# A change to a kernel

A Trainium2 kernel in raw Bass. Each change is traced through the code before it is run; then its result is given, and at the end why.

## The inputs

The reference program's inputs, by name, type and shape:

~~~text
L0_attn_x: float32 [8, 512, 128]
L0_attn_w_in: float32 [128, 512]
L0_attn_conv_w: float32 [256, 1, 4]
L0_attn_conv_b: float32 [256]
L0_attn_w_B: float32 [256, 16]
L0_attn_w_C: float32 [16, 256]
L0_attn_w_out: float32 [256, 128]
L0_ffn_W1: float32 [8, 128, 512]
L0_ffn_b1: float32 [8, 512]
L0_ffn_W2: float32 [8, 512, 128]
L0_ffn_b2: float32 [8, 128]
L0_ffn_gate_W: float32 [128, 8]
L0_ffn_shared_W: float32 [128, 128]
L0_ffn_shared_b: float32 [128]
L0_ffn_gamma: float32 [128]
L0_ffn_beta: float32 [128]
L1_attn_w_attn: float32 [128, 2056]
L1_attn_w_proj: float32 [1024, 128]
L1_attn_ln_w: float32 [64]
L1_ffn_router_w: float32 [8, 128]
L1_ffn_w1: float32 [8, 128, 512]
L1_ffn_b1: float32 [8, 512]
L1_ffn_w2: float32 [8, 512, 128]
L1_ffn_b2: float32 [8, 128]
~~~

## The kernel

This version passes the check below. Parts that the changes do not touch are left out, as marked.

~~~python
from contextlib import ExitStack
import concourse.bass as bass
from concourse import mybir
import numpy as np
F32 = mybir.dt.float32
BF16 = mybir.dt.bfloat16
I32 = mybir.dt.int32
ALU = mybir.AluOpType
ACT = mybir.ActivationFunctionType
AX = mybir.AxisListType
P = 128
B, S, D = 8, 512, 128
N = B * S
NT = N // P
TB = S // P
E = 8
H = 512
HC = H // P
TOP_K = 2
# ... lines 20 to 32 left out
KV, HD, RATIO = 8, 64, 2
# ... lines 34 to 37 left out
SCORE_SCALE = 2.0 ** 40
# ... lines 39 to 46 left out
class Counter:
    LEAD = 4
    def __init__(self, sem):
        self.sem = sem
    def wait(self, engine, count):
        engine.wait_ge(self.sem, count + self.LEAD)
    def by(self, instruction):
        instruction.then_inc(self.sem, 1)
class Chain:
    def __init__(self, engine, sem):
        self.engine, self.sem, self.n = engine, sem, 0
    def __call__(self, instruction):
        self.n += 1
        instruction.then_inc(self.sem, 1)
        self.engine.wait_ge(self.sem, self.n)
    def in_loop(self, instruction, trip, step, steps):
        instruction.then_inc(self.sem, 1)
        self.engine.wait_ge(self.sem, trip * steps + (self.n + step + 1))
    def loop_done(self, trips, steps):
        self.n += trips * steps
def flat(ap):
    return ap.rearrange("p a n -> p (a n)")
class Net:
    def __init__(self, nc, ctx, dram):
        self.nc, self.dram = nc, dram
        self.ctx = ctx
        self.counting = []
        sb = self.sbuf
        self.x = sb("stream", [P, NT, D])
        self.ident = sb("ident", [P, P])
        self.mean = sb("mean", [P, NT])
        self.rstd = sb("rstd", [P, NT])
        self.stats = sb("stats", [P, NT, 6])
        self.ln_tmp = sb("ln_tmp", [P, 4, NT])
        self.eps = sb("eps", [P, 1])
        self.gathered = [self.sem(f"gathered{u}", ctx) for u in range(RING)]
        self.scattered = [self.sem(f"scattered{u}", ctx) for u in range(RING)]
        self.laps = 0
        self.xn_rows = nc.dram_tensor("xn_rows", (N, D), F32, kind="Internal").ap()
        self.y_rows = nc.dram_tensor("y_rows", (TOP_K * N, D), F32, kind="Internal").ap()
# ... lines 87 to 90 left out
    def sem(self, name, ctx):
        if not any(ctx is c for c, _ in self.counting):
            numbers = []
            self.counting.append((ctx, numbers))
            ctx.callback(self.zero, numbers)
        handle = ctx.enter_context(self.nc.semaphore(name))
        [numbers for c, numbers in self.counting if c is ctx][0].append(handle.num)
        return handle
    def counters(self, names, prefix, ctx):
        found = {n: Counter(self.sem(f"{prefix}_{n}", ctx)) for n in names.split()}
        with self.nc.Block() as block:
            @block.sync
            def _(sp):
                for c in found.values():
                    sp.sem_inc(c.sem, Counter.LEAD)
        return found
    def zero(self, numbers):
        self.counting.pop()
        with self.nc.Block() as block:
            @block.sync
            def _(sp):
                left = sorted(numbers)
                while left:
                    n = next((k for k in range(len(left)) if left[k] != left[0] + k), len(left))
                    sp.sem_clear(range(left[0], left[0] + n))
                    left = left[n:]
def load_inputs(net, ctx):
    nc = net.nc
    loaded, made = net.sem("x_loaded", ctx), net.sem("ident_made", ctx)
    zeros = net.sbuf("zeros", [P, TOP_K * N // (RING * P), D], F32, ctx)
    with nc.Block() as block:
        @block.sync
        def _(sp):
            sp.dma_start(net.x[:, :, :], net.dram["x"].rearrange("(t p) d -> p t d", p=P)).then_inc(loaded, 16)
            sp.wait_ge(loaded, 16)
        @block.gpsimd
        def _(pool):
            pool.memset(net.eps[:, :], LN_EPS)
            pool.memset(net.ident[:, :], 0.0).then_inc(made, 1)
            pool.wait_ge(made, 1)
            pool.affine_select(out=net.ident[:, :], in_=net.ident[:, :], compare_op=ALU.not_equal, fill=1.0,
                               base=0, pattern=[[-1, P]], channel_multiplier=1).then_inc(made, 1)
            pool.memset(zeros[:, :, :], 0.0).then_inc(made, 1)
            pool.wait_ge(made, 3)
            parts = net.y_rows.rearrange("(u p r) d -> u p r d", u=RING, p=P)
            for u in range(RING):
# ... lines 137 to 143 stand in the diff
        var_ready = net.sem(f"{name}_var_ready", ctx)
        std_ready = net.sem(f"{name}_std_ready", ctx)
        var, std, diff, half = (net.ln_tmp[:, k, :] for k in range(4))
        with nc.Block() as block:
# ... lines 148 to 157 stand in the diff
                link(dve.tensor_tensor(diff, even, odd, ALU.subtract))
                link(dve.tensor_tensor(diff, diff, diff, ALU.mult))
                link(dve.tensor_tensor(var, net.stats[:, :, 2], net.stats[:, :, 5], ALU.add))
                link(dve.tensor_scalar(diff, diff, 0.25, None, ALU.mult))
                dve.scalar_tensor_tensor(out=var, in0=var, scalar=1.0 / D, in1=diff,
                                         op0=ALU.mult, op1=ALU.add).then_inc(var_ready, 1)
                dve.wait_ge(std_ready, 1)
                dve.reciprocal(net.rstd[:, :], std).then_inc(step, 1)
            @block.scalar
            def _(act):
                act.wait_ge(var_ready, 1)
                act.activation(std, var, ACT.Sqrt, bias=net.eps[:, 0:1]).then_inc(std_ready, 1)
def mixture(net, name, layer, experts):
    nc, dram = net.nc, net.dram
    two = layer == 0
    choices = TOP_K if two else 1
    tiles = SLOT_TILES_L0 if two else SLOT_TILES_L1
    cols = choices * NT
    rw = D + E if two else E
    pre = f"l{layer}"
    layer_norm_stats(net, name, net.x)
    with ExitStack() as ctx:
        sb = lambda n, s, d=F32: net.sbuf(f"{name}_{n}", s, d, ctx)
# ... lines 181 to 194 stand in the diff
        for u in range(2):
            ahead(k * 2 + (u + 1), 1 - u)
            behind(k * 2 + u, u)
    ahead(steps - 1, 1)
    behind(steps - 2, 0)
    behind(steps - 1, 1)
def meet_tokens(net, name, width, met, weights, bias, sources, store=False, kept=None):
    nc, dram = net.nc, net.dram
    steps = NT // TB
    with ExitStack() as ctx:
        xn = [net.sbuf(f"{name}_xn{u}", [P, TB, D], F32, ctx) for u in range(2)]
# ... lines 206 to 208 left out
        w_loaded = net.sem(f"{name}_w_loaded", ctx)
        stored = net.sem(f"{name}_xn_stored", ctx)
        c = net.counters("xn_ready xn_turned xn_free xt_ready met met_kept", name, ctx)
        with nc.Block() as block:
            @block.scalar
            def _(act):
                act.dma_start(weights[:, :], dram[sources[0]]).then_inc(w_loaded, 16)
                if bias is not None:
                    act.dma_start(bias[:, :], dram[sources[1]]).then_inc(w_loaded, 16)
                def copy(n, u):
                    c["xn_turned"].wait(act, n + 1)
                    c["met"].wait(act, n - 1)
                    c["xt_ready"].by(act.activation(xt[u][:, :], t_ps[u][:, :], ACT.Copy))
                pipelined(act, copy, lambda n, u: None, steps)
            @block.vector
            def _(dve):
                def normalise(n, u):
                    if store:
                        c["xn_free"].wait(dve, n - 1)
                    c["xn_turned"].wait(dve, n - 1)
                    for t in range(TB):
                        at = n * TB + t
# ... lines 231 to 234 left out
                def keep(n, u):
                    c["met"].wait(dve, n + 1)
# ... lines 237 to 242 left out
                dve.wait_ge(w_loaded, 32 if bias is not None else 16)
                pipelined(dve, normalise, keep, steps)
            @block.tensor
            def _(pe):
                def turn(n, u):
                    c["xn_ready"].wait(pe, n + 1)
                    c["xt_ready"].wait(pe, n - 1)
                    for t in range(TB):
                        last = pe.transpose(t_ps[u][:, t * P:(t + 1) * P], xn[u][:, t, :], net.ident[:, :])
                    c["xn_turned"].by(last)
                def meet(n, u):
                    c["xt_ready"].wait(pe, n + 1)
                    c["met_kept"].wait(pe, n - 1)
                    for t in range(TB):
                        last = pe.matmul(m_ps[u][:, t // 2, (t % 2) * width:(t % 2 + 1) * width],
                                         xt[u][:, t * P:(t + 1) * P], weights[:, :],
                                         start=True, stop=True, skip_group_check=True)
                    c["met"].by(last)
                pe.wait_ge(w_loaded, 32 if bias is not None else 16)
                pipelined(pe, turn, meet, steps)
            if store:
                @block.sync
                def _(sp):
                    rows = net.xn_rows.rearrange("(n t p) d -> n p t d", t=TB, p=P)
                    with sp.Fori(0, steps // 2) as k:
                        for u in range(2):
                            n = k * 2 + u
                            c["xn_ready"].wait(sp, n + 1)
                            sp.dma_start(rows[bass.ds(n, 1)].rearrange("a p t d -> (a p) t d"), xn[u][:, :, :]
# ... lines 272 to 281 stand in the diff
        before = sb("before", [P, P])
        ones = sb("ones", [P, P])
        preference = sb("preference", [P, E])
        column = sb("column", [P, P])
        token_id = sb("token_id", [P, cols])
        not_first = sb("not_first", [P, E, NT])
        big = sb("big", [P, NT, E])
        prob = sb("prob", [P, NT, E])
        pick = [sb(f"pick{c}", [P, NT, E]) for c in range(2)]
        chosen = sb("chosen", [P, NT, E])
        best = [sb(f"best{c}", [P, NT]) for c in range(2)]
        row = sb("row", [P, NT])
        by_expert = sb("by_expert", [P, E, NT])
        so_far = sb("so_far", [P, E, NT])
        rank = sb("rank", [P, NT, E])
        counts = sb("counts", [P, 4, E])
        counts_i = sb("counts_i", [P, E], I32)
        slot = sb("slot", [P, choices, NT])
        slot_i = sb("slot_i", [P, 2, cols], I32)
        hi_lo = sb("hi_lo", [P, 2, cols])
        lo_hot = [sb(f"lo_hot{u}", [P, G, P]) for u in range(2)]
        hi_hot = [sb(f"hi_hot{u}", [P, G, tiles]) for u in range(2)]
        ends = sb("ends", [P, tiles, E])
        table = sb("table", [P, 4, tiles])
# ... lines 306 to 311 stand in the diff
            def _(pool):
                link = Chain(pool, made)
                link(pool.memset(ones[:, :], 1.0))
                link(pool.memset(not_first[:, :, :], 1.0))
                link(pool.memset(not_first[:, :, 0:1], 0.0))
                link(pool.affine_select(out=before[:, :], in_=ones[:, :], compare_op=ALU.is_gt, fill=0.0,
                                        base=0, pattern=[[1, P]], channel_multiplier=-1))
                link(pool.iota(column[:, :], [[1, P]], base=0, channel_multiplier=0,
                               allow_small_or_imprecise_dtypes=True))
                link(pool.iota(preference[:, :], [[-1, E]], base=E, channel_multiplier=0,
                               allow_small_or_imprecise_dtypes=True))
                link(pool.iota(token_id[:, :], [[P, cols]], base=1, channel_multiplier=1,
                               allow_small_or_imprecise_dtypes=True))
            @block.scalar
# ... lines 326 to 331 stand in the diff
                pe.wait_ge(chosen_ready, 1)
                hits = chosen[:, :, :].rearrange("p t e -> p (t e)")
                pe.matmul(cnt_ps[:, 0, :], before[:, :], hits, start=True, stop=True)
                pe.matmul(cnt_ps[:, 1, :], ones[:, :], hits, start=True, stop=True,
                          skip_group_check=True).then_inc(counted, 1)
                for r in range(cols // G):
                    pe.wait_ge(hots_ready, r + 1)
                    for g in range(G):
                        last = pe.matmul(tab_ps[:, 0:tiles], lo_hot[r % 2][:, g, :], hi_hot[r % 2][:, g, :],
                                         start=r == 0 and g == 0, stop=r == cols // G - 1 and g == G - 1)
                    last.then_inc(hots_used, 1)
            @block.vector
            def _(dve):
                link = Chain(dve, step)
                dve.wait_ge(made, 7)
                logits = pre_sh[:, :, rw - E:rw]
                over_e = lambda a: a.unsqueeze(2).broadcast_to([P, NT, E])
                link(dve.tensor_reduce(row[:, :], logits, AX.X, ALU.max))
                dve.tensor_tensor(prob[:, :, :], logits, over_e(row[:, :]), ALU.subtract).then_inc(logits_ready, 1)
# ... lines 351 to 368 left out
                dve.sem_inc(chosen_ready, 1)
# ... lines 370 to 393 left out
                if not two:
# ... lines 395 to 397 left out
                    link(dve.tensor_tensor(weight[:, 0, :], weight[:, 1, :], best[0][:, :], ALU.mult))
                    link(dve.tensor_scalar(weight[:, 0, :], weight[:, 0, :], 0.5, None, ALU.mult))
                    link(dve.tensor_scalar(weight[:, 1, :], weight[:, 1, :], -FAR_AWAY, FAR_AWAY, ALU.mult, ALU.add))
                link(dve.tensor_tensor(rank[:, :, :], rank[:, :, :],
                                       counts[:, 3, :].unsqueeze(1).broadcast_to([P, NT, E]), ALU.add))
                for c in range(choices):
                    link(dve.tensor_tensor(big[:, :, :], rank[:, :, :], pick[c][:, :, :], ALU.mult))
                    link(dve.tensor_reduce(slot[:, c, :], big[:, :, :], AX.X, ALU.add))
                if not two:
                    link(dve.tensor_tensor(slot[:, 0, :], slot[:, 0, :], weight[:, 1, :], ALU.add))
                flat_slot = slot[:, :, :].rearrange("p c t -> p (c t)")
                link(dve.tensor_copy(slot_i[:, 0, :], flat_slot))
                link(dve.tensor_scalar(slot_i[:, 1, :], slot_i[:, 0, :], P - 1, None, ALU.bitwise_and))
                link(dve.tensor_scalar(slot_i[:, 0, :], slot_i[:, 0, :], 7, None, ALU.arith_shift_right))
                link(dve.tensor_copy(hi_lo[:, :, :], slot_i[:, :, :]))
# ... lines 413 to 428 stand in the diff
                link(dve.tensor_scalar(tile_expert[:, :], table[0:1, 0, :], float(E - 1), None, ALU.min))
                dve.wait_ge(hots_used, cols // G)
                full = table[:, 1, :]
                link(dve.tensor_scalar(full, tab_ps[:, 0:tiles], 1.0, None, ALU.subtract))
                link(dve.tensor_scalar(table[:, 2, :], full, 0.0, 1.0e6, ALU.is_lt, ALU.mult))
                link(dve.tensor_tensor(back_of[:, :], full, table[:, 2, :], ALU.add))
                link(dve.tensor_scalar(table[:, 2, :], full, float(N), float(-N), ALU.is_ge, ALU.mult))
                link(dve.tensor_tensor(table[:, 3, :], full, table[:, 2, :], ALU.add))
                link(dve.tensor_scalar(row_of[:, :], table[:, 3, :], 0.0, None, ALU.max))
def expert_tiles(net, name, tiles, experts, row_of, back_of, tile_expert):
    nc = net.nc
    R = RING
    trips = tiles // R
    with ExitStack() as ctx:
        sb = lambda n, s, d=F32: net.sbuf(f"{name}_{n}", s, d, ctx)
# ... lines 444 to 456 left out
        passed = net.sem(f"{name}_passed", ctx)
        c = net.counters("row_ix_ready back_ix_ready turned xt_ready w_ready h_ready act_ready y_ready y_kept",
                         f"{name}_e", ctx)
        with nc.Block() as block:
            @block.gpsimd
            def _(pool):
# ... lines 463 to 470 left out
                def until(counter, count):
                    counter.wait(pool, count)
                    pool.sem_inc(passed, 1)
                def until_scattered(lap, u):
                    pool.wait_ge(scattered[u], 16 * lap + scattered_before)
                    pool.sem_inc(passed, 1)
                for u in range(R):
                    c["row_ix_ready"].by(pool.tensor_copy(row_ix[u][:, :], row_of[:, u:u + 1]))
                for u in range(R):
                    c["row_ix_ready"].wait(pool, u + 1)
# ... lines 481 to 503 left out
            def _(dve):
# ... lines 505 to 507 left out
                def keep(lap, j, r):
                    c["y_ready"].wait(dve, j + 1)
# ... lines 510 to 514 left out
                with dve.Fori(0, trips - 1) as k:
                    for r in range(R):
                        j = k * R + r
                        c["y_kept"].wait(dve, j)
                        weights(j + (R - 1), (r + R - 1) % R)
                        keep(k, j, r)
                for j in range(tiles - R, tiles):
                    if j + R - 1 < tiles:
                        c["y_kept"].wait(dve, j)
# ... lines 524 to 526 left out
            def _(act):
                def turn_copy(j, u):
                    c["turned"].wait(act, j + 1)
                    c["h_ready"].wait(act, j - 1)
                    c["xt_ready"].by(act.activation(xg_t[u][:, :], t_ps[u][:, 0:P], ACT.Copy))
                def gelu(j, r):
                    c["h_ready"].wait(act, j + 1)
                    c["y_ready"].wait(act, j - 1)
# ... lines 535 to 551 left out
            def _(pe):
                def turn(lap, j, r):
                    pe.wait_ge(gathered[r], 16 * lap + (16 + gathered_before))
                    c["xt_ready"].wait(pe, j - 1)
                    c["turned"].by(pe.transpose(t_ps[r % 2][:, 0:P], xg[r][:, :], net.ident[:, :]))
                def hidden(j, r):
                    c["xt_ready"].wait(pe, j + 1)
                    c["w_ready"].wait(pe, j + 1)
                    c["act_ready"].wait(pe, j - 1)
# ... lines 561 to 564 left out
                def output(j, r):
                    c["act_ready"].wait(pe, j + 1)
                    c["y_kept"].wait(pe, j - 1)
                    for k in range(HC):
                        last = pe.matmul(y_ps[r % 2][:, 0:D], hid[r % 2][:, k, :],
                                         wb[r][:, W2_AT + k * D:W2_AT + (k + 1) * D], start=k == 0, stop=k == HC - 1)
                    c["y_ready"].by(last)
# ... lines 572 to 574 left out
                with pe.Fori(0, trips - 1) as t:
                    for r in range(R):
                        j = t * R + r
                        turn(t + (r + 2) // R, j + 2, (r + 2) % R)
                        hidden(j + 1, (r + 1) % R)
                        output(j, r)
                for j in range(tiles - R, tiles):
                    if j + 2 < tiles:
                        turn((j + 2) // R, j + 2, (j + 2) % R)
# ... lines 584 to 668 stand in the diff
    with ExitStack() as ctx:
        sb = lambda n, s, d=F32: net.sbuf(f"mb_{n}", s, d, ctx)
        sem = lambda n: net.sem(f"mb_{n}", ctx)
        w_in = sb("w_in", [P, 2 * DI])
        w_out = sb("w_out", [P, IC, D])
# ... lines 674 to 678 left out
        xn = [sb(f"xn{u}", [P, TB, D]) for u in range(2)]
# ... lines 680 to 691 left out
        w_loaded, padded, xn_ready, turned, xt_ready = (sem(n) for n in ("w_loaded", "padded", "xn_ready", "turned", "xt_ready"))
        xz_ready, xp_ready, conv_step, conv_ready, xc_ready = (sem(n) for n in ("xz_ready", "xp_ready", "conv_step", "conv_ready", "xc_ready"))
        gate_ready, u_ready, taken_ready, state_ready = (sem(n) for n in ("gate_ready", "u_ready", "taken_ready", "state_ready"))
        y_ready, gated_ready, o_ready, added = (sem(n) for n in ("y_ready", "gated_ready", "o_ready", "added"))
        loads = [(w_in, "w_in"), (w_out, "w_out"), (w_b, "w_b"), (w_c, "w_c"), (conv_w, "conv_w"), (conv_b, "conv_b")]
        with nc.Block() as block:
            @block.sync
            def _(sp):
                for dst, src in loads:
                    sp.dma_start(dst[:], dram[src]).then_inc(w_loaded, 16)
            @block.gpsimd
            def _(pool):
                for u in range(2):
                    pool.memset(xp[u][:, :, 0:DC - 1], 0.0).then_inc(padded, 1)
                pool.memset(keep[:, :], KEEP).then_inc(padded, 1)
            @block.vector
            def _(dve):
                dve.wait_ge(w_loaded, 16 * len(loads))
                dve.wait_ge(padded, 3)
                with dve.Fori(0, B // 2) as k:
                    for u in range(2):
                        b = k * 2 + u
                        dve.wait_ge(turned, b)
                        for t in range(TB):
                            at = b * TB + t
                            dve.tensor_scalar(xn[u][:, t, :], flat(net.x[:, bass.ds(at, 1), :]),
                                              net.mean[:, bass.ds(at, 1)], net.rstd[:, bass.ds(at, 1)],
                                              ALU.subtract, ALU.mult).then_inc(xn_ready, 1)
# ... lines 720 to 734 left out
                        dve.tensor_tensor_scan(state[u][:, :], keep[:, :], taken[u][:, :], 0.0,
                                               ALU.mult, ALU.add).then_inc(state_ready, 1)
# ... lines 737 to 741 left out
                        rows = net.x[:, bass.ds(b * TB, TB), :]
                        dve.tensor_tensor(rows, rows, y_ps[:, 0, :].rearrange("p (t d) -> p t d", t=TB),
                                          ALU.add).then_inc(added, 1)
            @block.scalar
            def _(act):
                with act.Fori(0, B // 2) as k:
                    for u in range(2):
                        b = k * 2 + u
                        act.wait_ge(turned, b + 1)
                        act.activation(xt[u][:, :], t_ps[:, :], ACT.Copy).then_inc(xt_ready, 1)
                        act.wait_ge(xz_ready, b + 1)
                        act.activation(xp[u][:, :, DC - 1:], z_ps[:, 0:IC, :], ACT.Copy).then_inc(xp_ready, 1)
                        act.activation(gate[u][:, :, :], z_ps[:, IC:, :], ACT.Silu).then_inc(gate_ready, 1)
                        for c in range(IC):
                            act.wait_ge(conv_ready, b * IC + (c + 1))
                            act.activation(xc[u][:, c, :], conv[u][:, c, :], ACT.Silu,
                                           bias=conv_b[:, c:c + 1]).then_inc(xc_ready, 1)
                        act.wait_ge(u_ready, b + 1)
                        act.activation(taken[u][:, :], u_ps[0:DS, :], ACT.Copy, scale=TAKE).then_inc(taken_ready, 1)
            @block.tensor
            def _(pe):
                pe.wait_ge(w_loaded, 16 * len(loads))
                with pe.Fori(0, B // 2) as k:
                    for u in range(2):
# ... lines 766 to 783 left out
                        pe.wait_ge(added, b)
# ... lines 785 to 795 left out
def power_attention(net):
    nc, dram = net.nc, net.dram
    layer_norm_stats(net, "pa", net.x)
    with ExitStack() as ctx:
        sb = lambda n, s, d=F32: net.sbuf(f"pa_{n}", s, d, ctx)
        sem = lambda n: net.sem(f"pa_{n}", ctx)
# ... lines 802 to 846 left out
        m = {n: sem(n) for n in names.split()}
        loads = [(w_g, "w_group"), (w_gate, "w_gate"), (w_proj, "w_proj"), (ln_w, "ln_w"),
                 (rope_c, "rope_c"), (rope_s, "rope_s"), (select, "select")]
        with nc.Block() as block:
            @block.sync
            def _(sp):
                for dst, src in loads:
                    sp.dma_start(dst[:], dram[src]).then_inc(m["w_loaded"], 16)
            @block.gpsimd
            def _(pool):
                link = Chain(pool, m["made"])
                link(pool.memset(one[:, :], 1.0))
                link(pool.memset(score_min[:, :], SCORE_SCALE * SCORE_MIN))
                link(pool.memset(head_eps[:, :], HEAD_EPS))
                for u in range(2):
                    link(pool.memset(v[u][:, :, HD:], 1.0))
                link(pool.memset(mask_b[:, :], 0.0))
                link(pool.affine_select(out=mask_b[:, :], in_=mask_b[:, :], compare_op=ALU.is_ge, fill=MASKED,
                                        base=0, pattern=[[1, P]], channel_multiplier=-1))
            @block.vector
            def _(dve):
                link = Chain(dve, m["prepared"])
                link(dve.tensor_copy(ident_b[:, :], net.ident[:, :]))
                dve.wait_ge(m["w_loaded"], 16 * len(loads))
                values = w_g[:, :, ROPE_W:]
                link(dve.tensor_reduce(v_mean[:, :], values, AX.X, ALU.add))
                link(dve.tensor_scalar(v_mean[:, :], v_mean[:, :], 1.0 / HD, None, ALU.mult))
                link(dve.tensor_tensor(values, values, v_mean[:, :].unsqueeze(2).broadcast_to([P, KV, HD]), ALU.subtract))
                link(dve.tensor_scalar(w_proj[:, :, :], w_proj[:, :, :], ln_w[:, 0:1], None, ALU.mult))
        with nc.Block() as block:
            @block.vector
            def _(dve):
                with dve.Fori(0, B) as b:
# ... lines 880 to 893 left out
                    def largest(g, u):
# ... lines 895 to 897 left out
                        at = lambda i: a[u][:, block_at(i, i):block_at(i, i) + (TB - i) * P]
                        dve.tensor_tensor(top[:, P:], a[u][:, P:S], at(1), ALU.max).then_inc(m["topped_step"], 1)
                        dve.wait_ge(m["topped_step"], 2 * n + 1)
                        dve.tensor_tensor(top[:, 2 * P:], top[:, 2 * P:], at(2), ALU.max).then_inc(m["topped_step"], 1)
                        dve.wait_ge(m["topped_step"], 2 * n + 2)
                        dve.tensor_tensor(top[:, 3 * P:], top[:, 3 * P:], at(3), ALU.max).then_inc(m["topped"], 1)
                    def divide(g, u):
# ... lines 905 to 910 left out
                        dve.scalar_tensor_tensor(out=den[:, :], in0=top_row[:, :], scalar=DEN_EPS, in1=o_view[:, :, HD],
                                                 op0=ALU.mult, op1=ALU.add).then_inc(m["den_step"], 1)
# ... lines 913 to 917 left out
                        dve.tensor_tensor(y[g % 2][:, :, u, :], o_view[:, :, 0:HD],
                                          den[:, :].unsqueeze(2).broadcast_to([P, TB, HD]), ALU.mult).then_inc(m["y_raw"], 1)
                    def sum_squares(g, u):
# ... lines 921 to 923 left out
                        dve.tensor_reduce(sq_sum[:, :, u], y_sq[:, :, :], AX.X, ALU.add).then_inc(m["sq_summed"], 1)
                    for t in range(TB):
                        at = b * TB + t
                        dve.wait_ge(m["x_turned"], b)
                        dve.tensor_scalar(xn[:, t, :], flat(net.x[:, bass.ds(at, 1), :]), net.mean[:, bass.ds(at, 1)],
                                          net.rstd[:, bass.ds(at, 1)], ALU.subtract, ALU.mult).then_inc(m["xn_ready"], 1)
                    dve.wait_ge(m["gate_z"], b + 1)
                    dve.tensor_scalar(gate_x[:, :], g_ps[0:KV, :], GATE_BIAS, None, ALU.add).then_inc(m["gate_x"], 1)
# ... lines 932 to 935 left out
                    dve.scalar_tensor_tensor(out=gate_x[:, :], in0=gate_x[:, :], scalar=0.0, in1=gate_e[:, :],
                                             op0=ALU.min, op1=ALU.subtract).then_inc(m["gate_log"], 1)
                    dve.wait_ge(m["gate_log"], b + 1)
                    dve.tensor_tensor_scan(gate_sum[:, :], one[0:KV, :], gate_x[:, :], 0.0,
                                           ALU.mult, ALU.add).then_inc(m["gate_sum"], 1)
# ... lines 941 to 956 left out
                    rows = net.x[:, bass.ds(b * TB, TB), :]
                    dve.tensor_tensor(rows, rows, g_ps[:, :].rearrange("p (t d) -> p t d", t=TB),
                                      ALU.add).then_inc(m["added"], 1)
            @block.gpsimd
            def _(pool):
                with pool.Fori(0, B) as b:
                    def add_up(g):
# ... lines 964 to 967 left out
                        pool.tensor_tensor(qk[g % 2][:, :, 0:ROPE_W], rope_a[:, :, :], rope_b[:, :, :],
                                           ALU.add).then_inc(m["roped"], 1)
                    def scale(g):
                        pool.wait_ge(m["y_rstd"], b * KV + (g + 1))
                        pool.tensor_tensor(y[g % 2][:, :, :, :].rearrange("p t u d -> p (t u) d"),
                                           y[g % 2][:, :, :, :].rearrange("p t u d -> p (t u) d"),
                                           y_rstd[g % 2][:, :, :].rearrange("p t u -> p (t u)").unsqueeze(2)
                                           .broadcast_to([P, TB * RATIO, HD]), ALU.mult).then_inc(m["y_ready"], 1)
# ... lines 976 to 983 left out
            def _(act):
                with act.Fori(0, B) as b:
                    def square(g, u):
# ... lines 987 to 990 left out
                        act.activation(a[u][:, :], s_ps[:, 0:SCORE_W], ACT.Square, bias=score_min[:, 0:1],
                                       scale=SCORE_SCALE * HD ** -0.5).then_inc(m["squared"], 1)
# ... lines 993 to 996 left out
                    def decay_off(g):
# ... lines 998 to 1000 left out
                        for i in range(TB - 1):
                            at = block_at(i, i + 1)
# ... lines 1003 to 1005 left out
                    def decay_diagonal(g):
                        act.wait_ge(m["masked"], b * KV + (g + 1))
                        for i in range(TB):
                            at = block_at(i, i)
# ... lines 1010 to 1023 left out
                    def inverse_root(g):
                        act.wait_ge(m["sq_summed"], b * (2 * KV) + (2 * g + 2))
                        act.wait_ge(m["y_ready"], b * KV + max(g - 1, 0))
                        act.activation(y_rstd[g % 2][:, :, :], sq_sum[:, :, :], ACT.Ln, bias=head_eps[:, 0:1],
                                       scale=1.0 / HD).then_inc(m["y_ln"], 1)
                        act.wait_ge(m["y_ln"], b * KV + (g + 1))
                        act.activation(y_rstd[g % 2][:, :, :], y_rstd[g % 2][:, :, :], ACT.Exp,
                                       scale=-0.5).then_inc(m["y_rstd"], 1)
# ... lines 1032 to 1063 left out
            def _(pe):
                with pe.Fori(0, B) as b:
# ... lines 1066 to 1095 left out
                    def score(g, u):
# ... lines 1097 to 1099 left out
                        rows = slice(u * HD, (u + 1) * HD)
                        for i in range(TB):
                            at = block_at(i, i)
# ... lines 1103 to 1105 left out
                    def value(g, u):
# ... lines 1107 to 1110 left out
                        for j in range(TB):
                            for i in range(j + 1):
                                at = block_at(i, j)
# ... lines 1114 to 1116 left out
                    def turn_top(g, u, qs, ys):
# ... lines 1118 to 1120 left out
                        for t in range(TB):
                            src = a[u] if t == 0 else top
# ... lines 1123 to 1175 left out
        net = Net(nc, ctx, dram)
# ... lines 1177 to 1182 left out
            def _(sp):
                sp.dma_start(out.rearrange("b (t p) d -> p (b t) d", p=P), net.x[:, :, :]).then_inc(stored, 16)
                sp.wait_ge(stored, 16)
def load_experts(net, name, source, ctx):
    experts = net.sbuf(name, [P, E, EXPERT_W], F32, ctx)
    loaded = net.sem(f"{name}_loaded", ctx)
    with net.nc.Block() as block:
        @block.sync
        def _(sp):
            sp.dma_start(experts[:, :, :], net.dram[source]).then_inc(loaded, 16)
            sp.wait_ge(loaded, 16)
# ... lines 1194 to 1212 left out
def lay_out(i):
# ... lines 1214 to 1221 left out
    def rows(v):
# ... lines 1223 to 1258 left out
~~~

## The check

Each version is built for the chip and then run in the instruction-level simulator with its race detector on. The run must end, and the outputs must be finite and agree with the reference within bounds. A version can fail by a data race, a semaphore race, a deadlock, NaN or inf, wrong values, a read of memory that it has not written, or a refusal by the build. The simulator fills memory that was never written with NaN and refuses most reads of bytes that still belong to an earlier tile. The race detector takes semaphore waits and drains, with what follows from them, as order. Queue order serves between TensorE's matmuls and transposes, except in the row-tile case below; on another engine it does not order a compute instruction's write after an earlier compute instruction's read, whatever the distance. It also counts as data races, when nothing orders them, two engines on one PSUM bank and 32-partition quadrant, reads included; two matmuls from different row tiles of one tiling mode into one bank and quadrant; and two Pool instructions in which different Q7 cores both read or both write the same 16 partitions, the cores being counted from each operand's start partition. A wait on an engine's compute instruction covers its earlier compute instructions. Most reads of SBUF or PSUM bytes last written under another tensor's name are refused, padding included.

## Change 1, to the kernel above

~~~diff
--- before.py
+++ after.py
@@ -137,7 +137,7 @@
                 pool.dma_start(parts[u], zeros[:, :, :]).then_inc(net.scattered[u], 16)
             for u in range(RING):
                 pool.wait_ge(net.scattered[u], 16)
-def layer_norm_stats(net, name, src):
+def layer_norm_stats(net, name, src=None):
     nc = net.nc
     with ExitStack() as ctx:
         step = net.sem(f"{name}_ln_step", ctx)
@@ -148,10 +148,14 @@
             @block.vector
             def _(dve):
                 link = Chain(dve, step)
-                with dve.Fori(0, NT) as t:
-                    dve.bn_stats(flat(net.stats[:, bass.ds(t, 1), :]), flat(src[:, bass.ds(t, 1), :])).then_inc(step, 1)
-                link.loop_done(NT, 1)
-                dve.wait_ge(step, link.n)
+                if src is not None:
+                    with dve.Fori(0, NT // 8) as k:
+                        for u in range(8):
+                            t = bass.ds(k * 8 + u, 1)
+                            last = dve.bn_stats(flat(net.stats[:, t, :]), flat(src[:, t, :]))
+                        last.then_inc(step, 1)
+                    link.loop_done(NT // 8, 1)
+                    dve.wait_ge(step, link.n)
                 even, odd = net.stats[:, :, 1], net.stats[:, :, 4]
                 link(dve.tensor_tensor(half, even, odd, ALU.add))
                 link(dve.tensor_scalar(net.mean[:, :], half, 0.5, None, ALU.mult))
@@ -181,14 +185,15 @@
         shared_w = sb("shared_w", [P, rw])
         shared_b = sb("shared_b", [P, rw])
         pre_sh = sb("pre_sh", [P, NT, rw])
+        mixed = sb("mixed", [P, NT, D]) if two else None
         weight = sb("weight", [P, TOP_K, NT])
         row_of = sb("row_of", [P, tiles], I32)
         back_of = sb("back_of", [P, tiles], I32)
         tile_expert = sb("tile_expert", [1, tiles], I32)
         meet_tokens(net, name, rw, pre_sh, shared_w, shared_b, (f"{pre}_shared_w", f"{pre}_shared_b"), store=True)
-        route(net, name, layer, choices, tiles, cols, rw, pre_sh, weight, row_of, back_of, tile_expert)
+        route(net, name, layer, choices, tiles, cols, rw, pre_sh, mixed, weight, row_of, back_of, tile_expert)
         expert_tiles(net, name, tiles, experts, row_of, back_of, tile_expert)
-        combine(net, name, layer, choices, rw, pre_sh, weight)
+        combine(net, name, layer, choices, mixed, weight)
 def pipelined(engine, ahead, behind, steps):
     ahead(0, 0)
     with engine.Fori(0, steps // 2 - 1) as k:
@@ -272,10 +277,10 @@
                                          ).then_inc(stored, 16)
                             sp.wait_ge(stored, 16 * n + 16)
                             sp.sem_inc(c["xn_free"].sem, 1)
-def route(net, name, layer, choices, tiles, cols, rw, pre_sh, weight, row_of, back_of, tile_expert):
+def route(net, name, layer, choices, tiles, cols, rw, pre_sh, mixed, weight, row_of, back_of, tile_expert):
     nc = net.nc
     two = layer == 0
-    G = 16
+    G = 8
     with ExitStack() as ctx:
         sb = lambda n, s, d=F32: net.sbuf(f"{name}_{n}", s, d, ctx)
         sem = lambda n: net.sem(f"{name}_{n}", ctx)
@@ -306,6 +311,7 @@
         cnt_ps = net.psum(f"{name}_cnt_ps", [P, 2, NT * E], ctx)
         tab_ps = net.psum(f"{name}_tab_ps", [P, 512], ctx)
         made, step, exps_ready, logits_ready = sem("r_made"), sem("r_step"), sem("r_exps"), sem("r_logits")
+        shared_ready = sem("r_shared")
         chosen_ready, counted, hots_ready, hots_used = sem("r_chosen"), sem("r_counted"), sem("r_hots"), sem("r_used")
         with nc.Block() as block:
             @block.gpsimd
@@ -326,6 +332,14 @@
             def _(act):
                 act.wait_ge(logits_ready, 1)
                 act.activation(prob[:, :, :], prob[:, :, :], ACT.Exp).then_inc(exps_ready, 1)
+                if two:
+                    for t in range(0, NT, 8):
+                        last = act.activation(mixed[:, t:t + 8, :], pre_sh[:, t:t + 8, 0:D], ACT.Gelu)
+                    last.then_inc(shared_ready, 1)
+                    act.wait_ge(shared_ready, 1)
+                    for t in range(0, NT, 8):
+                        act.activation(mixed[:, t:t + 8, :], mixed[:, t:t + 8, :], ACT.Copy, scale=0.5
+                                       ).then_inc(shared_ready, 1)
             @block.tensor
             def _(pe):
                 pe.wait_ge(made, 7)
@@ -413,16 +427,13 @@
                 for r in range(cols // G):
                     if r >= 2:
                         dve.wait_ge(hots_used, r - 1)
-                    at = slice(r * G, (r + 1) * G)
-                    lo = hi_lo[:, 1, at].unsqueeze(2).broadcast_to([P, G, P])
-                    hi = hi_lo[:, 0, at].unsqueeze(2).broadcast_to([P, G, tiles])
-                    ids = token_id[:, at].unsqueeze(2).broadcast_to([P, G, tiles])
-                    link(dve.tensor_tensor(lo_hot[r % 2][:, :, :], column[:, :].unsqueeze(1).broadcast_to([P, G, P]),
-                                           lo, ALU.is_equal))
-                    link(dve.tensor_tensor(hi_hot[r % 2][:, :, :],
-                                           column[:, 0:tiles].unsqueeze(1).broadcast_to([P, G, tiles]), hi, ALU.is_equal))
-                    dve.tensor_tensor(hi_hot[r % 2][:, :, :], hi_hot[r % 2][:, :, :], ids,
-                                      ALU.mult).then_inc(hots_ready, 1)
+                    for g in range(G):
+                        col = r * G + g
+                        dve.tensor_scalar(lo_hot[r % 2][:, g, :], column[:, :], hi_lo[:, 1, col:col + 1], None,
+                                          ALU.is_equal)
+                        last = dve.tensor_scalar(hi_hot[r % 2][:, g, :], column[:, 0:tiles], hi_lo[:, 0, col:col + 1],
+                                                 token_id[:, col:col + 1], ALU.is_equal, ALU.mult)
+                    last.then_inc(hots_ready, 1)
                 link(dve.tensor_tensor(ends[:, :, :], column[:, 0:tiles].unsqueeze(2).broadcast_to([P, tiles, E]),
                                        counts[:, 2, :].unsqueeze(1).broadcast_to([P, tiles, E]), ALU.is_ge))
                 link(dve.tensor_reduce(table[:, 0, :], ends[:, :, :], AX.X, ALU.add))
@@ -584,85 +595,93 @@
                     if j + 1 < tiles:
                         hidden(j + 1, (j + 1) % R)
                     output(j, j % R)
-def combine(net, name, layer, choices, rw, pre_sh, weight):
+def combine(net, name, layer, choices, mixed, weight):
     nc, dram = net.nc, net.dram
     two = layer == 0
+    steps, rings = NT // TB, 4
     with ExitStack() as ctx:
         sb = lambda n, s, d=F32: net.sbuf(f"{name}_{n}", s, d, ctx)
-        sem = lambda n: net.sem(f"{name}_{n}", ctx)
-        yl = [sb(f"yl{u}", [P, choices, D]) for u in range(4)]
-        mixed = sb("mixed", [P, NT, D])
+        yl = [sb(f"yl{u}", [P, choices, TB, D]) for u in range(rings)]
         norm_w = sb("norm_w", [P, 2, D])
-        loaded = [sem(f"y_loaded{u}") for u in range(4)]
-        w_loaded, step, used, shared_ready = sem("norm_w_loaded"), sem("c_step"), sem("y_used"), sem("shared_ready")
-        rows = net.y_rows.rearrange("(c t p) d -> t p c d", c=TOP_K, p=P)
+        loaded = [net.sem(f"{name}_y_loaded{u}", ctx) for u in range(rings)]
+        w_loaded, step = net.sem(f"{name}_norm_w_loaded", ctx), net.sem(f"{name}_c_step", ctx)
+        c = net.counters("first_added used beta_added", f"{name}_c", ctx)
+        rows = net.y_rows.rearrange("(c n t p) d -> n c p t d", c=TOP_K, t=TB, p=P)
         with nc.Block() as block:
             @block.sync
             def _(sp):
                 if two:
                     sp.dma_start(norm_w[:, :, :], dram["l0_norm_w"]).then_inc(w_loaded, 16)
-                sp.sem_inc(used, 4)
-                with sp.Fori(0, NT // 4) as k:
-                    for u in range(4):
-                        t = k * 4 + u
-                        sp.wait_ge(used, t + 1)
-                        sp.dma_start(yl[u][:, :, :],
-                                     rows[bass.ds(t, 1), :, 0:choices, :].rearrange("a p c d -> p (a c) d")
-                                     ).then_inc(loaded[u], 16)
+                for n in range(steps):
+                    u = n % rings
+                    c["used"].wait(sp, n + 1 - rings)
+                    for k in range(choices):
+                        sp.dma_start(yl[u][:, k, :, :], rows[n, k]).then_inc(loaded[u], 16)
             if two:
-                @block.scalar
-                def _(act):
-                    for t in range(0, NT, 8):
-                        last = act.activation(mixed[:, t:t + 8, :], pre_sh[:, t:t + 8, 0:D], ACT.Gelu)
-                        last.then_inc(shared_ready, 8)
+                @block.gpsimd
+                def _(pool):
+                    pool.wait_ge(w_loaded, 16)
+                    pool.tensor_scalar(norm_w[:, :, :], norm_w[:, :, :], 0.5, None, ALU.mult).then_inc(step, 1)
+                    pool.wait_ge(step, 1)
+                    c["beta_added"].by(pool.tensor_tensor(net.x[:, :, :], net.x[:, :, :], norm_w[:, 1, :].unsqueeze(1)
+                                                          .broadcast_to([P, NT, D]), ALU.add))
             @block.vector
             def _(dve):
-                link = Chain(dve, step)
-                if two:
-                    dve.wait_ge(w_loaded, 16)
-                    link(dve.tensor_scalar(norm_w[:, :, :], norm_w[:, :, :], 0.5, None, ALU.mult))
-                    link(dve.tensor_tensor(net.x[:, :, :], net.x[:, :, :],
-                                           norm_w[:, 1, :].unsqueeze(1).broadcast_to([P, NT, D]), ALU.add))
-                with dve.Fori(0, NT // 4) as k:
-                    for u in range(4):
-                        t = k * 4 + u
-                        here = flat(mixed[:, bass.ds(t, 1), :])
-                        dve.wait_ge(loaded[u], 16 * k + 16)
-                        if two:
-                            dve.wait_ge(shared_ready, t + 1)
-                            link.in_loop(dve.tensor_scalar(here, here, 0.5, None, ALU.mult), k, u * 2, 8)
-                            link.in_loop(dve.scalar_tensor_tensor(
-                                out=here, in0=yl[u][:, 0, :], scalar=weight[:, 0, bass.ds(t, 1)], in1=here,
-                                op0=ALU.mult, op1=ALU.add), k, u * 2 + 1, 8)
+                for n in range(steps):
+                    u = n % rings
+                    dve.wait_ge(loaded[u], 16 * choices * (n // rings + 1))
+                    tiles = range(n * TB, (n + 1) * TB)
+                    if not two:
+                        for t in tiles:
                             last = dve.scalar_tensor_tensor(
-                                out=here, in0=yl[u][:, 1, :], scalar=weight[:, 1, bass.ds(t, 1)], in1=here,
-                                op0=ALU.mult, op1=ALU.add)
-                            last.then_inc(used, 1)
-                        else:
-                            here = flat(net.x[:, bass.ds(t, 1), :])
-                            dve.scalar_tensor_tensor(
-                                out=here, in0=yl[u][:, 0, :], scalar=weight[:, 0, bass.ds(t, 1)], in1=here,
-                                op0=ALU.mult, op1=ALU.add).then_inc(used, 1)
-                dve.wait_ge(used, NT + 4)
+                                out=net.x[:, t, :], in0=yl[u][:, 0, t % TB, :], scalar=weight[:, 0, t:t + 1],
+                                in1=net.x[:, t, :], op0=ALU.mult, op1=ALU.add)
+                        c["used"].by(last)
+                        continue
+                    for t in tiles:
+                        last = dve.scalar_tensor_tensor(
+                            out=mixed[:, t, :], in0=yl[u][:, 0, t % TB, :], scalar=weight[:, 0, t:t + 1],
+                            in1=mixed[:, t, :], op0=ALU.mult, op1=ALU.add)
+                    c["first_added"].by(last)
+                    c["first_added"].wait(dve, n + 1)
+                    for t in tiles:
+                        last = dve.scalar_tensor_tensor(
+                            out=mixed[:, t, :], in0=yl[u][:, 1, t % TB, :], scalar=weight[:, 1, t:t + 1],
+                            in1=mixed[:, t, :], op0=ALU.mult, op1=ALU.add)
+                    c["used"].by(last)
+                    c["used"].wait(dve, n + 1)
+                    for t in tiles:
+                        last = dve.bn_stats(net.stats[:, t, :], mixed[:, t, :])
+                    last.then_inc(step, 1)
+                c["used"].wait(dve, steps)
         if two:
             add_normalised(net, name, mixed, norm_w)
 def add_normalised(net, name, mixed, norm_w):
     nc = net.nc
-    layer_norm_stats(net, f"{name}_out", mixed)
+    layer_norm_stats(net, f"{name}_out")
     with ExitStack() as ctx:
-        normed, scaled, added = (net.sem(f"{name}_{n}", ctx) for n in ("normed", "scaled", "added"))
+        centred, added = (net.sem(f"{name}_{n}", ctx) for n in ("centred", "added"))
         with nc.Block() as block:
             @block.vector
             def _(dve):
-                with dve.Fori(0, NT) as t:
-                    here = flat(mixed[:, bass.ds(t, 1), :])
-                    dve.tensor_scalar(here, here, net.mean[:, bass.ds(t, 1)], net.rstd[:, bass.ds(t, 1)],
-                                      ALU.subtract, ALU.mult).then_inc(normed, 1)
-                dve.wait_ge(normed, NT)
-                dve.tensor_tensor(mixed[:, :, :], mixed[:, :, :],
-                                  norm_w[:, 0, :].unsqueeze(1).broadcast_to([P, NT, D]), ALU.mult).then_inc(scaled, 1)
-                dve.wait_ge(scaled, 1)
-                dve.tensor_tensor(net.x[:, :, :], net.x[:, :, :], mixed[:, :, :], ALU.add).then_inc(added, 1)
+                def centre(n):
+                    for t in range(n * TB, (n + 1) * TB):
+                        last = dve.scalar_tensor_tensor(
+                            out=mixed[:, t, :], in0=mixed[:, t, :], scalar=net.mean[:, t:t + 1], in1=norm_w[:, 0, :],
+                            op0=ALU.subtract, op1=ALU.mult)
+                    last.then_inc(centred, 1)
+                def add(n):
+                    dve.wait_ge(centred, n + 1)
+                    for t in range(n * TB, (n + 1) * TB):
+                        last = dve.scalar_tensor_tensor(
+                            out=net.x[:, t, :], in0=mixed[:, t, :], scalar=net.rstd[:, t:t + 1], in1=net.x[:, t, :],
+                            op0=ALU.mult, op1=ALU.add)
+                    last.then_inc(added, 1)
+                centre(0)
+                for n in range(NT // TB):
+                    if n + 1 < NT // TB:
+                        centre(n + 1)
+                    add(n)
 def mamba(net):
     nc, dram = net.nc, net.dram
     layer_norm_stats(net, "mb", net.x)
~~~

### Trace

1. The hunks in order.
 - `layer_norm_stats`: optional `src`; the bn_stats loop becomes 4 trips of 8 (NT = 4096/128 = 32), with one `step` increment per trip.
 - `mixture`: `mixed` [P,32,128] is allocated here for layer 0 and passed to `route` and `combine`.
 - `route`: G goes from 16 to 8. New semaphore `shared_ready`. ACT writes Gelu and then a 0.5 scale into `mixed`. One-hots are built by per-column `tensor_scalar`.
 - `combine`: 4 `yl` ring slots of [P,choices,4,128], semaphores `loaded[u]`, `w_loaded`, `step`, counters `first_added used beta_added`; Pool now handles `norm_w` and the beta add; DVE does bn_stats inside the loop.
 - `add_normalised`: statistics without `src`, then a two-stage centre/add.

2. Bn_stats loop. Trip k touches tiles 8k..8k+7: 0..7 first, 24..31 last. Only the eighth instruction has `then_inc(step, 1)`, and a wait on an engine's instruction covers the earlier ones. `loop_done(4, 1)` makes `link.n` 4, and `dve.wait_ge(step, link.n)` asks for 4, exactly what four trips deliver. With `src=None` the chain starts at 0 on a fresh semaphore, so the first `link` waits for 1. Counts agree.

3. Who writes `net.stats` for the `src=None` call? `combine` does, on DVE, for t = 0..31 over 8 steps, in an earlier block. Its last bn_stats has no following DVE wait, since `c["used"].wait(dve, steps)` names the preceding add. In the original, `dve.reciprocal(net.rstd...)` also ends its block with no wait before later blocks read `rstd`, so the kernel depends on the block boundary as order; the printed lines do not show its contents.

4. ACT in `route`. Four Gelu instructions write `mixed` tiles 0-7 to 24-31; the last raises `shared_ready` to 1, then `act.wait_ge(shared_ready, 1)`. The four scaling copies are issued only behind that wait, so their increments cannot meet it. `pre_sh` columns 0..127 come from `meet_tokens`, a block earlier; the logits are columns 128..135. Operands are SBUF and `Copy` with `scale` is used elsewhere. Lines 351 to 368 are left out; no printed line writes `pre_sh` in this block. Every byte of `mixed` is written under this name before `combine` reads it.

5. One-hots. Layer 0 has cols = 64, so 8 rounds; layer 1 has 32, so 4. Round 0 fills buffer 0 with columns 0..7, round 1 buffer 1, and round 2 waits `hots_used` >= 1, which PE posts after its last round-0 matmul. Round 7 waits for 6, that is, round 5, the previous user of buffer 1. The final wait is `cols // G` = 8. `hots_ready` is posted on the last `hi_hot` write and so covers the `lo_hot` writes before it. `hi_lo` is closed by its `link`, and `token_id` and `column` by `made` >= 7. Are two pointer scalars legal? The Trainium skill's VectorE page demands that they share a dtype; `hi_lo` and `token_id` are both F32. (column == hi) * id equals the old product. PE uses the same G for its loop and its start/stop flags.

6. Space. `mixed` takes 32*128*4 = 16 KiB for longer, while `lo_hot` falls from 16 to 8 KiB and `hi_hot` halves. `yl` becomes 4*2*4*128*4 = 16 KiB against 4 KiB. Growth is small, and the total cannot be formed from printed lines.

7. `combine` loading. LEAD is 4: n = 0 waits `used` >= 1 and n = 3 waits >= 4, both met by the lead. n = 4 waits >= 5, the first release of slot 0; n = 7 waits >= 8. Each step issues two DMAs on `loaded[u]` in layer 0; DVE waits 32 on the first lap and 64 on the second, full totals. `rows[n, k]` is [p,t,d] at row c*N + (4n+t)*128 + p, the same as before.

8. `combine` DVE. Step 0 adds choice 0 into tiles 0..3, waits `first_added`, adds choice 1, waits `used`, then runs bn_stats on the finished tiles. Step 7 does the same for 28..31. Layer 1 adds straight into `net.x` with one post per step, and no Pool block exists there. Data order holds on DVE.

9. `combine` Pool against DVE. Pool scales `norm_w`, then adds beta into `net.x`. DVE in layer 0 touches `mixed`, `yl`, `weight`, `net.stats` only, so these buffers do not meet. Both Pool instructions keep each core on its own partitions, all in SBUF.

10. Which increments can meet Pool's wait? Pool has `...ALU.mult).then_inc(step, 1)` and then `pool.wait_ge(step, 1)`. DVE has, in the same block on the same handle, `last = dve.bn_stats(...)` and `last.then_inc(step, 1)`, eight times. Does anything order DVE's first increment behind Pool's wait? DVE waits on `loaded[u]`, `first_added` and `used`, posted by SP's DMAs and by DVE itself. `beta_added`, the only other signal from Pool, is awaited nowhere in the printed code. SP's waits are on `used`. So no path leads from Pool to DVE.

11. Could `w_loaded` close it? SP issues that DMA first, but the Trainium skill's DMA page says that issue order does not order completion, and only Pool waits for it. DVE may therefore finish step 0 and raise `step` to 1 while Pool's scaling is still running. The wait at 1 would then pass on DVE's post, and the beta add would read `norm_w[:, 1, :]` half-written. The GPSIMD page adds that consecutive Pool instructions are no barrier between cores. In likely timing Pool's own post comes first, so values could stay right; the ambiguity of the wait remains on every schedule.

12. `add_normalised`. `centre(0)`, then `centre(1)`, `add(0)`: `add(n)` waits `centred` >= n+1, covering tiles 4n..4n+3; the last waits 8, with eight posts. (m - mean)*w*rstd + x matches the old order up to rounding, with `norm_w` already halved and beta already added. This closes.

13. Weighing: build rules, counts and values show nothing wrong. The one fault is the shared `step` in layer 0's `combine`: a threshold of 1 that either Pool's or DVE's unordered increment meets. It exists whatever the timing, whereas the data race behind it needs DVE to be early. The forecast is a report of a semaphore race.

Verdict before the run: it fails with a semaphore race (chance of passing: 6 in 100).

### Result

The version failed with a semaphore race.

~~~text
SemaphoreRace: DVE (I-1862) increments semaphore 146:m0_c_step from 1 to 2 and is not ordered after Pool (I-1845)'s wait for it >= 1, which can be met by Pool (I-1843) (incremented it to 1) and also by this update: on hardware the wait may pass after either.
~~~

## Trying a fix

Step 10 found it. In 146:m0_c_step, I-1843 is Pool's halving (0 to 1), I-1845 its wait for 1, and I-1862 DVE's `last.then_inc(step, 1)` (1 to 2). Pool's wait needs a semaphore that only Pool raises; DVE's count can stay.

~~~diff
--- before.py
+++ after.py
@@ -606,4 +606,5 @@
         loaded = [net.sem(f"{name}_y_loaded{u}", ctx) for u in range(rings)]
         w_loaded, step = net.sem(f"{name}_norm_w_loaded", ctx), net.sem(f"{name}_c_step", ctx)
+        halved = net.sem(f"{name}_norm_w_halved", ctx)
         c = net.counters("first_added used beta_added", f"{name}_c", ctx)
         rows = net.y_rows.rearrange("(c n t p) d -> n c p t d", c=TOP_K, t=TB, p=P)
@@ -622,6 +623,6 @@
                 def _(pool):
                     pool.wait_ge(w_loaded, 16)
-                    pool.tensor_scalar(norm_w[:, :, :], norm_w[:, :, :], 0.5, None, ALU.mult).then_inc(step, 1)
-                    pool.wait_ge(step, 1)
+                    pool.tensor_scalar(norm_w[:, :, :], norm_w[:, :, :], 0.5, None, ALU.mult).then_inc(halved, 1)
+                    pool.wait_ge(halved, 1)
                     c["beta_added"].by(pool.tensor_tensor(net.x[:, :, :], net.x[:, :, :], norm_w[:, 1, :].unsqueeze(1)
                                                           .broadcast_to([P, NT, D]), ALU.add))
~~~

Only the halving raises `halved`, so the wait for 1 names one instruction and orders the beta add behind it. `step` then has DVE's eight posts and no wait inside this block. One more semaphore is taken and cleared by `zero`; SBUF does not change. What remains is a fault that the stop at `m0_c_step` hid, in `add_normalised` or in layer 1; the printed waits and totals there close. Chance of passing: 91 in 100.

The patched version passed the check.

The run confirms that a semaphore raised by Pool alone cures the race, and no second fault appeared; the patched version was not run on a chip. It adds no order between Pool and DVE, keeps their overlap and all of the change, and costs one semaphore. Moving DVE's `last.then_inc(step, 1)` to a handle of its own would serve too. That nothing waits for `step` or `beta_added` inside the block did not trouble the check.

## Why change 1 failed

A wait for at least a count may meet another increment that could meet it in place of one it counted only if that increment is ordered after the wait, or after the increments which the wait counted. The first half stands in the message; the other is a settled point of the race detector. Before the change, DVE did the halving and the beta add itself, and `combine` had no Pool block, so every post of `step` and every wait on it came from one engine.

On a chip, if DVE posted first, Pool's wait would no longer show that the scaling had finished. The add's output and its `net.x` and `norm_w` operands are each core's own partitions, so the exposure is a core's own write and read without a valid wait; whether values go wrong there was not tested, and the early DVE post looks unlikely in timing.

The trace in hindsight. Steps 10 and 13 decided it and hold. Step 11 is right that `w_loaded` orders nothing for DVE, but it cites the rule about different Q7 cores, which bears little on operands that keep to each core's own partitions. Its claim that the add would read `norm_w[:, 1, :]` half-written is too strong: by the Trainium skill's GPSIMD page a core starts its share of the add after finishing its own share of the scaling, so an early pass removes the guarantee but is not shown to give wrong values. Step 3 rested on the unseen contents of a block boundary for the last bn_stats; the patched version adds no wait there and passes, so the check accepts that order. Step 4 leaned on left-out lines for `pre_sh`; the patched version keeps the lines that step 4 traced, and the check has no objection to them.

To carry over. When a change moves work to a second engine and keeps a local semaphore, list every increment of that handle in the block and check that each one is needed by the wait, is ordered after it, or is ordered after the increments that it counts.
